# A change to a kernel

A Trainium2 kernel in raw Bass. Each change is traced through the code before it is run; then its result is given, and at the end why.

## The inputs

The reference program's inputs, by name, type and shape:

~~~text
x: float32 [8, 112, 512]
ctx_2048: float32 [8, 375, 512]
L0_xattn_q_w: float32 [512, 512]
L0_xattn_q_b: float32 [512]
L0_xattn_k_w: float32 [512, 512]
L0_xattn_k_b: float32 [512]
L0_xattn_v_w: float32 [512, 512]
L0_xattn_v_b: float32 [512]
L0_xattn_k_img_w: float32 [512, 512]
L0_xattn_k_img_b: float32 [512]
L0_xattn_v_img_w: float32 [512, 512]
L0_xattn_v_img_b: float32 [512]
L0_xattn_o_w: float32 [512, 512]
L0_xattn_o_b: float32 [512]
L0_xattn_norm_q_w: float32 [512]
L0_xattn_norm_k_w: float32 [512]
L0_xattn_norm_k_img_w: float32 [512]
L0_ffn_W1: float32 [8, 512, 1024]
L0_ffn_b1: float32 [8, 1024]
L0_ffn_W2: float32 [8, 1024, 1024]
L0_ffn_b2: float32 [8, 1024]
L0_ffn_W3: float32 [8, 1024, 512]
L0_ffn_b3: float32 [8, 512]
L0_ffn_Wg: float32 [512, 8]
L0_ffn_bg: float32 [8]
~~~

## The kernel

This version passes the check below. Parts that the changes do not touch are left out, as marked.

~~~python
from contextlib import ExitStack
import concourse.bass as bass
from concourse import mybir
F32 = mybir.dt.float32
F32R = mybir.dt.float32r
U32 = mybir.dt.uint32
I32 = mybir.dt.int32
ALU = mybir.AluOpType
ACT = mybir.ActivationFunctionType
AX = mybir.AxisListType
P = 128
B, L, D = 8, 112, 512
NC = D // P
NH, HD = 16, 32
IMG, KEYS = 257, 375
TXT = KEYS - IMG
IMGE = IMG + 1
KT = 3
TAIL = KEYS - 2 * P
TOK = L + KEYS
E, H = 8, 1024
T = B * L
BLOCK = 256
MAX_BLOCKS = (2 * T - E) // BLOCK + E
PIECE = 2048
PIECES = 8
LN_EPS, RMS_EPS = 1e-5, 1e-6
WQ, WKI, WK, WVI, WV, WO = range(6)
V_QB, V_KB, V_KIB, V_VB, V_VIB, V_NQ, V_NK, V_NKI = range(8)
SLOT = {n: i for i, n in enumerate(("xT", "q", "k0", "k1", "o", "k2", "k3", "v0", "ms", "v1", "rb", "v2"))}
FILL = {0: [("xT", 0, 1), ("q", 0, 6)], 1: [("q", 6, 16)], 2: [("k0", 0, 4)], 3: [("k0", 4, 8), ("k1", 0, 2)],
        4: [("o", 0, 2)], 5: [("o", 2, 4)], 6: [("k1", 2, 8)], 7: [("k2", 0, 4)],
        8: [("k2", 4, 8), ("k3", 0, 2)], 9: [("k3", 2, 8)], 10: [("v0", 0, 2)], 11: [("v0", 2, 4), ("ms", 0, 1)],
        12: [("v1", 0, 2), ("rb", 0, 1)], 13: [("v1", 2, 4)], 14: [("v2", 0, 2)], 15: [("v2", 2, 4)]}
GROUPS = {"k": 8, "x": 1, "q": 16, "o": 4, "v": 4, "m": 1, "r": 1}
STAGE_AT = {h: [n for n, lo, hi in f if hi == GROUPS[n[0]]] for h, f in FILL.items()}
CHUNKS = [range(0, 4), range(4, 8)] + [range(8 + 2 * i, 10 + 2 * i) for i in range(4)]
KEYS_AT = {13: 1, 14: 2, 15: 3}
LAG = 2
FIRST, LAST, DONE = 0, B - 1, B
def tile_use(name, b):
    i = SLOT[name]
    short = i - (i > SLOT["o"])
    if isinstance(b, int) and b <= FIRST:
        g = (b + 1) * (len(SLOT) - 1) + short
        return g % 3, g // 3
    if isinstance(b, int) and b >= LAST:
        g = 12 * LAST + 10 + (b - LAST)
        return g % 3, g // 3
    return (10 + i) % 3, 4 * b + (10 + i) // 3
AFTER = 12 * LAST + 12
ROWS = (MAX_BLOCKS + 1) * BLOCK // P
ZERO_STORES = 2 * -(-ROWS // B)
def cross_attention_moe(nc, x, ctxT, ctx_last, wT, vecs, o_b, wg, bg, experts, b12, b3, out):
    with ExitStack() as ctx:
        def sb(name, shape, dt=F32):
            return ctx.enter_context(nc.sbuf_tensor(name, shape, dt))
        def psum(name, shape):
            return ctx.enter_context(nc.psum_tensor(name, shape, F32))
        def sem(name):
            return ctx.enter_context(nc.semaphore(name))
        slots_d = nc.dram_tensor("slots_d", ((MAX_BLOCKS + 1) * BLOCK, D), F32).ap()
        y_d = nc.dram_tensor("y_d", (MAX_BLOCKS * BLOCK, D), F32).ap()
        x1_d = nc.dram_tensor("x1_d", (B, L, D), F32).ap()
        vlast_d = nc.dram_tensor("vlast_d", (B, D), F32).ap()
# ... lines 66 to 69 left out
        xb, xn, xr, x1 = sb("xb", [P, D]), sb("xn", [P, D]), sb("xr", [P, D]), sb("x1", [P, D])
# ... lines 71 to 81 left out
        st1, mv1, ve1, rs1 = sb("st1", [P, 6]), sb("mv1", [P, 2]), sb("ve1", [P, 1]), sb("rs1", [P, 1])
# ... lines 83 to 89 left out
        def part(n):
            off[0] += n
            return scr[:, off[0] - n:off[0]]
        kn = part(2 * NC * KEYS).rearrange("p (b c k) -> p b c k", b=2, c=NC)
        vn = part(2 * KT * D).rearrange("p (b t d) -> p b t d", b=2, t=KT)
        cr = part(NC * KEYS).rearrange("p (c k) -> p c k", c=NC)
# ... lines 96 to 108 left out
        cH = c2[:, 0:1500].rearrange("p (c k) -> p c k", c=NC)
        cL = c2[:, 1500:3000].rearrange("p (c k) -> p c k", c=NC)
# ... lines 111 to 132 left out
        EH = [w2[:, i * PIECE:(i + 1) * PIECE] for i in range(4)]
        EL = [w2[:, (4 + i) * PIECE:(5 + i) * PIECE] for i in range(4)]
# ... lines 135 to 140 left out
        tiles = psum("tiles", [P, 3, 512])
# ... lines 142 to 147 left out
        S = {n: sem(n) for n in (
# ... lines 149 to 159 left out
        tile_free = [sem(f"tile_free{i}") for i in range(3)]
# ... lines 161 to 165 left out
        def taken(eng, name, b):
            bank, cnt = tile_use(name, b)
            eng.wait_ge(tile_free[bank], cnt + 1)
        block = ctx.enter_context(nc.Block())
        def bodies(eng, body):
            body(-1, 1)
            body(FIRST, 0)
            with eng.Fori(0, (B - 2) // 2) as i:
                body(2 * i + 1, 1)
                body(2 * i + 2, 0)
            body(LAST, 1)
            body(DONE, 0)
        fixed = lambda b, v: isinstance(b, int) and b == v
        has_prep = lambda b: not (fixed(b, LAST) or fixed(b, DONE))
        has_tail = lambda b: not (fixed(b, -1) or fixed(b, FIRST))
        has_heads = lambda b: not (fixed(b, -1) or fixed(b, DONE))
        def split_ctx(act, n):
            act.wait_ge(S["c_in"], 16 * n)
            act.activation(cH, cr, ACT.Copy).then_inc(S["ch_done"], 1)
        @block.sync
        def _(sp):
            sp.dma_start(vec[:, :, :], vecs).then_inc(S["vec_in"], 16)
            order = (WQ, WKI, WK, WVI, WV, WO)
            for i, m in enumerate(order):
                if i >= 2:
                    sp.wait_ge(S["wh_done"], i - 1)
                    sp.wait_ge(S["wl_done"], i - 1)
                sp.dma_start(raw_w[i % 2], wT[m]).then_inc(wraw_in[i % 2], 16)
                if i == 0:
                    sp.dma_start(xb[0:L, :], x[0]).then_inc(S["x_in"], 16)
                if i == 1:
                    sp.dma_start(cr, ctxT[0]).then_inc(S["c_in"], 16)
                    sp.dma_start(xlT[:, :, :], ctx_last).then_inc(S["xl_in"], 16)
            sp.wait_ge(S["zeroed"], 1)
            zero = xn2[:, :, :].rearrange("p b d -> p (b d)")
# ... lines 201 to 206 left out
            def body(b, p):
                if has_prep(b):
                    if not isinstance(b, int) or b < LAST - 1:
                        sp.wait_ge(S["ch_done"], b + 2)
                        sp.wait_ge(S["cl_done"], b + 2)
                        sp.dma_start(cr, ctxT[bass.ds(b + 2, 1)].rearrange("a p c k -> (a p) c k")).then_inc(S["c_in"], 16)
                    sp.wait_ge(S["xn_done"], b + 2)
                    row = LAST if fixed(b, LAST - 1) else b + 2
                    sp.dma_start(xb[0:L, :], x[bass.ds(row, 1)].rearrange("a p d -> (a p) d")).then_inc(S["x_in"], 16)
                if fixed(b, -1):
                    sp.wait_ge(S["vlast_sb"], 1)
                    sp.dma_start(vlast_d, vlast).then_inc(S["vlast_out"], 16)
                    sp.wait_ge(S["vlast_out"], 16)
                if has_tail(b):
                    taken(sp, "o", b)
                    sp.dma_start(x1_d[bass.ds(b - 1, 1)].rearrange("a p d -> (a p) d"), x1[0:L, :]).then_inc(S["x1_stored"], 16)
                if has_heads(b):
                    sp.dma_start(xr[0:L, :], x[bass.ds(b, 1)].rearrange("a p d -> (a p) d")).then_inc(S["xr_in"], 16)
                if has_prep(b):
                    taken(sp, "v2", b)
                    sp.dma_start(vn[0:1, 1 - p, KT - 1, :], vlast_d[bass.ds(b + 1, 1), :]).then_inc(S["vrow_in"], 16)
            body(-1, 1)
            body(FIRST, 0)
            with sp.Fori(0, (B - 2) // 2 - 1) as i:
# ... lines 231 to 281 left out
        def _(pool):
# ... lines 283 to 291 left out
            pool.dma_start(b12s[:, :, :], b12).then_inc(S["small_in"], 16)
            pool.memset(rs1[:, :], 0.0).then_inc(S["consts"], 1)
            pool.wait_ge(S["consts"], 1)
            def rstd(b_count, mv, ve, rs, tag):
                pool.wait_ge(S[tag + "_mv"], b_count)
                pool.tensor_tensor(ve[0:L, :], mv[0:L, 1:2], lneps[0:L, :], ALU.add).then_inc(S[tag + "_var"], 1)
                pool.wait_ge(S[tag + "_var"], b_count)
                pool.tensor_tensor(rs[0:L, :], ve[0:L, :], mhalf[0:L, 0:1], ALU.pow).then_inc(S[tag + "_rstd"], 1)
            rstd(1, mv1, ve1, rs1, "ln1")
            def head_queries(b, p, c):
                pool.wait_ge(S["q_done"], b + 1)
                if not (fixed(b, 0) and c < 2):
                    pool.wait_ge(S["s_ready"], NH * b + 4 * (c - 1))
                pool.tensor_tensor(qz[:, c % 2, :, :], qn[:, p, c:c + 1, :].to_broadcast([P, 4, L]),
                                   rows_of[:, :].unsqueeze(2).to_broadcast([P, 4, L]), ALU.mult).then_inc(S["qz_done"], 1)
            def body(b, p):
                if has_heads(b):
                    head_queries(b, p, 1)
                if has_heads(b):
                    if fixed(b, FIRST):
                        pool.wait_ge(S["small_in"], 64)
                    pool.wait_ge(S["xr_in"], 16 * (b + 1))
                    pool.tensor_tensor(xr[0:L, :], xr[0:L, :], obr[0:L, :], ALU.add).then_inc(S["xr_ob"], 1)
                    head_queries(b, p, 2)
                if has_tail(b):
                    rstd(b, mv2, ve2, rs2, "ln2")
                if has_heads(b):
                    head_queries(b, p, 3)
                if has_prep(b):
                    n = b + 1
                    pool.wait_ge(S["squares"], (NC + 1) * n + 3)
                    pool.tensor_tensor(sq[:, 0, :], sq[:, 0, :], sq[:, 1, :], ALU.add).then_inc(S["sum_a"], 1)
                    rstd(b + 3, mv1, ve1, rs1, "ln1")
                    pool.wait_ge(S["squares"], (NC + 1) * (n + 1))
                    pool.tensor_tensor(sq[:, 2, :], sq[:, 2, :], sq[:, 3, :], ALU.add).then_inc(S["sum_a"], 1)
                    pool.wait_ge(S["sum_a"], 2 * (n + 1))
                    pool.tensor_tensor(sq[:, 0, :], sq[:, 0, :], sq[:, 2, :], ALU.add).then_inc(S["sum_b"], 1)
                    taken(pool, "ms", b)
                    pool.tensor_tensor(rr[:, :], msb[:, :], mhalf[:, :], ALU.pow).then_inc(S["r_done"], 1)
                    pool.wait_ge(S["r_done"], n + 1)
                    if fixed(b, -1):
                        pool.wait_ge(S["nq_done"], 3)
                    pool.tensor_tensor(diag.rearrange("p (t n) -> p t n", t=4), ident[:, :].unsqueeze(1).to_broadcast([P, 4, P]),
                                       rr[:, :].unsqueeze(2).to_broadcast([P, 4, P]), ALU.mult).then_inc(S["diag_done"], 1)
                    head_queries(b + 1, 1 - p, 0)
# ... lines 337 to 345 left out
            for b in range(B):
                if b >= 4:
                    pool.wait_ge(S["fin_b"], b - 3)
                for c in range(2):
                    pool.indirect_dma_start(
                        out=fin[b % 4][1 + c][0:L, :], out_offset=None, in_=y_d,
                        in_offset=bass.IndirectOffsetOnAxis(ap=slotu[0:L, c, b:b + 1], axis=0)).then_inc(fin_in[b % 4], 16)
        @block.scalar
        def _(act):
            for i, m in enumerate((WQ, WKI, WK, WVI, WV, WO)):
                act.wait_ge(wraw_in[i % 2], 16 * (i // 2 + 1))
                act.activation(wH(m), raw_w[i % 2], ACT.Copy).then_inc(S["wh_done"], 1)
                if i == 1:
                    split_ctx(act, 1)
                    act.wait_ge(S["xl_in"], 16)
                    act.activation(xl2[:, 0, :, :], xlT[:, :, :], ACT.Copy).then_inc(S["xlh"], 1)
            def stage(name, b, p):
                n = b + 1
                if name == "o":
                    return
                bank, cnt = tile_use(name, b)
                if name == "xT":
                    act.wait_ge(tile_ready[bank], cnt + 1)
                    act.activation(xs2[:, 0, :, :], tiles[:, bank, 0:NC * L].rearrange("p (c q) -> p c q", c=NC),
                                   ACT.Copy).then_inc(S["xh_done"], 1)
                if name in ("v0", "v1", "v2"):
                    t = int(name[1])
                    rows = P if t < 2 else TAIL
                    act.wait_ge(tile_ready[bank], cnt + 1)
                    act.activation(vn[0:rows, 1 - p, t, :], tiles[0:rows, bank, :], ACT.Copy).then_inc(tile_free[bank], 1)
                if name == "q":
                    taken(act, "q", b)
                    act.activation(sq[:, :, 0:L], qn[:, 1 - p, :, :], ACT.Square).then_inc(S["squares"], 1)
                if name[0] == "k":
                    taken(act, name, b)
                    c = int(name[1])
                    act.activation(sq[:, c, L:TOK], kn[:, 1 - p, c, :], ACT.Square).then_inc(S["squares"], 1)
            def weigh(b, p, h):
                s = h % 4
                act.wait_ge(S["max_done"], NH * b + h + 1)
                act.activation(probs[0:L, s, 0:IMG], scores[0:L, h % 2, 0:IMG], ACT.Exp,
                               bias=nmax[0:L, s, 0:1], accum_out=sums[0:L, s, 0:1])
                act.activation(probs[0:L, s, IMG:KEYS], scores[0:L, h % 2, IMG:KEYS], ACT.Exp,
                               bias=nmax[0:L, s, 1:2], accum_out=sums[0:L, s, 1:2]).then_inc(S["exp_done"], 1)
            def take_transposed(b, h):
                act.wait_ge(S["t_ready"], NH * b + h + 1)
                if not (fixed(b, 0) and h < 8):
                    act.wait_ge(S["pv_ready"], NC * b + h // 4 - 1)
                act.activation(probT[:, h % 8, :, :], ptb[:, h % 2, 0:KT * L].rearrange("p (t q) -> p t q", t=KT),
                               ACT.Copy).then_inc(S["pt_done"], 1)
            def take_attended(b, g):
                act.wait_ge(S["pv_ready"], NC * b + g + 1)
                act.activation(a2[:, 0, g, :], pvb[:, 0:L], ACT.Identity, bias=vbias[:, g:g + 1]).then_inc(S["ah_done"], 1)
            def body(b, p):
                for h in range(NH):
                    if h == 0 and has_prep(b):
                        stage("xT", b, p)
                        if not fixed(b, -1):
                            split_ctx(act, b + 2)
                    if has_heads(b):
                        weigh(b, p, h)
                    if h < LAG:
                        if has_tail(b):
                            take_transposed(b - 1, NH - LAG + h)
                    elif has_heads(b):
                        take_transposed(b, h - LAG)
                    if h == 2 and has_tail(b):
                        take_attended(b - 1, 3)
                    if h in (6, 10, 14) and has_heads(b):
                        take_attended(b, (h - 6) // 4)
                    for name in STAGE_AT[h]:
                        if name != "xT" and has_prep(b):
                            stage(name, b, p)
                    if fixed(b, -1) and h == 15:
                        act.wait_ge(S["vlast_mm"], 1)
                        act.activation(vlast, pvb[0:B, :], ACT.Copy).then_inc(S["vlast_sb"], 1)
                        act.wait_ge(S["vbias_done"], 1)
            bodies(act, body)
            for b in range(B):
# ... lines 425 to 428 left out
                act.activation(xt[:, b % 2, :, :], tiles[:, g % 3, 0:NC * L].rearrange("p (c q) -> p c q", c=NC),
                               ACT.Copy).then_inc(tile_free[g % 3], 1)
            act.wait_ge(S["route"], 3)
            act.activation(ex[0:L], lg[0:L], ACT.Exp).then_inc(S["g_exp"], 1)
            act.wait_ge(S["slots_done"], 1)
            e = act.value_load(ebi[0:1, 0:1], min_val=0, max_val=E - 1)
            def convert(use, slot):
                act.wait_ge(raw_in[slot], 16 * (use + 1))
                act.activation(EH[slot], raw[slot], ACT.Copy).then_inc(S["eh_done"], 1)
            def split_input(j):
                act.wait_ge(S["xT_ready"], j + 1)
                act.activation(xTH, xTb[:, :, :].rearrange("p b (c n) -> p (b c) n", n=BLOCK), ACT.Copy).then_inc(S["xTh_done"], 1)
# ... lines 441 to 465 left out
        def _(dve):
# ... lines 467 to 473 left out
            dve.wait_ge(S["vec_in"], 16)
            dve.tensor_scalar(nq[:, :], vec[:, V_NQ, :], float(HD) ** -0.5, None, ALU.mult).then_inc(S["nq_done"], 1)
            dve.tensor_tensor(vbias[:, :], vec[:, V_VB, :], vec[:, V_VIB, :], ALU.add).then_inc(S["vbias_done"], 1)
            def split_ctx_low(n):
                dve.wait_ge(S["ch_done"], n)
                dve.tensor_tensor(cL, cr, cH.bitcast(F32), ALU.subtract).then_inc(S["cl_done"], 1)
            def ln_stats(count, src, st, mv, tag):
                dve.bn_stats(st[0:L, :], src[0:L, :]).then_inc(S[tag + "_stats"], 1)
                dve.wait_ge(S[tag + "_stats"], count)
                dve.sem_inc(S["aggr"], 1)
                dve.bn_aggr(mv[0:L, :], st[0:L, :]).then_inc(S[tag + "_mv"], 1)
            def ln_apply(count, dst, src, mv, rs, tag, done):
                dve.wait_ge(S[tag + "_rstd"], count)
                dve.tensor_scalar(dst, src[0:L, :], mv[0:L, 0:1], rs[0:L, 0:1], ALU.subtract, ALU.mult).then_inc(S[done], 1)
            dve.wait_ge(S["x_in"], 16)
            ln_stats(1, xb, st1, mv1, "ln1")
            for i, m in enumerate((WQ, WKI, WK, WVI, WV, WO)):
                dve.wait_ge(S["wh_done"], i + 1)
                dve.tensor_tensor(wL(m), raw_w[i % 2], wH(m).bitcast(F32), ALU.subtract).then_inc(S["wl_done"], 1)
                if i == 0:
                    ln_apply(1, xn[0:L, :], xb, mv1, rs1, "ln1", "xn_done")
                if i == 1:
                    split_ctx_low(1)
                    dve.wait_ge(S["xlh"], 1)
                    dve.tensor_tensor(xl2[:, 1, :, :], xlT[:, :, :], xl2[:, 0, :, :].bitcast(F32), ALU.subtract).then_inc(S["xll"], 1)
            dve.wait_ge(S["wl_done"], 6)
            dve.memset(probs[:, :, KEYS:KT * P], 0.0)
            def normalise_keys(tile, p, c):
                k = kn[:, 1 - p, c, :]
                dve.scalar_tensor_tensor(k[:, 0:IMG], k[:, 0:IMG], vec[:, V_NKI, c:c + 1], tile[:, L:L + IMG], ALU.mult, ALU.mult)
                dve.scalar_tensor_tensor(k[:, IMG:KEYS], k[:, IMG:KEYS], vec[:, V_NK, c:c + 1], tile[:, L + IMG:TOK],
                                         ALU.mult, ALU.mult).then_inc(S["k_done"], 1)
            def stage(name, b, p):
                n = b + 1
                bank, cnt = tile_use(name, b)
                tile = tiles[:, bank, :]
                if name in ("v0", "v1", "v2"):
                    return
                if name == "o":
                    dve.wait_ge(tile_ready[bank], cnt + 1)
                    dve.wait_ge(S["xr_ob"], b)
                    dve.tensor_tensor(x1[0:L, :], tile[0:L, :], xr[0:L, :], ALU.add).then_inc(tile_free[bank], 1)
                    dve.wait_ge(tile_free[bank], cnt + 1)
                    ln_stats(b, x1, st2, mv2, "ln2")
                    return
                if name == "rb":
                    dve.wait_ge(tile_ready[bank], cnt + 1)
                    for c in range(NC):
                        q = qn[:, 1 - p, c, :]
                        last = dve.scalar_tensor_tensor(q, q, nq[:, c:c + 1], tile[:, 0:L], ALU.mult, ALU.mult)
                    last.then_inc(S["q_done"], 1)
                    normalise_keys(tile, p, 0)
                    return
                if name == "xT":
                    dve.wait_ge(S["xh_done"], n + 1)
                    dve.tensor_tensor(xs2[:, 1, :, :], tile[:, 0:NC * L].rearrange("p (c q) -> p c q", c=NC),
                                      xs2[:, 0, :, :].bitcast(F32), ALU.subtract).then_inc(tile_free[bank], 1)
                    return
                dve.wait_ge(tile_ready[bank], cnt + 1)
                if name == "q":
                    dve.tensor_tensor(qn[:, 1 - p, :, :], tile[:, 0:NC * L].rearrange("p (c q) -> p c q", c=NC),
                                      vec[:, V_QB, :].unsqueeze(2).to_broadcast([P, NC, L]), ALU.add).then_inc(tile_free[bank], 1)
                elif name == "ms":
                    dve.tensor_scalar(msb[:, :], tile[:, 0:4], 1.0 / D, RMS_EPS, ALU.mult, ALU.add).then_inc(tile_free[bank], 1)
                else:
                    c = int(name[1])
                    dve.tensor_scalar(kn[:, 1 - p, c, 0:IMG], tile[:, 0:IMG], vec[:, V_KIB, c:c + 1], None, ALU.add)
                    dve.tensor_scalar(kn[:, 1 - p, c, IMG:KEYS], tile[:, IMGE:IMGE + TXT], vec[:, V_KB, c:c + 1], None,
                                      ALU.add).then_inc(tile_free[bank], 1)
            def maxima(b, h):
                dve.wait_ge(S["s_ready"], NH * b + h + 1)
                dve.tensor_reduce(nmax[0:L, h % 4, 0:1], scores[0:L, h % 2, 0:IMG], AX.X, ALU.max, negate=True)
                dve.tensor_reduce(nmax[0:L, h % 4, 1:2], scores[0:L, h % 2, IMG:KEYS], AX.X, ALU.max, negate=True).then_inc(S["max_done"], 1)
            def normalise(b, h):
                s = h % 4
                dve.wait_ge(S["exp_done"], NH * b + h + 1)
                dve.reciprocal(rsum[0:L, s, :], sums[0:L, s, :]).then_inc(S["rsum_done"], 1)
                dve.wait_ge(S["rsum_done"], NH * b + h + 1)
                dve.tensor_scalar(probs[0:L, s, 0:IMG], probs[0:L, s, 0:IMG], rsum[0:L, s, 0:1], None, ALU.mult)
                dve.tensor_scalar(probs[0:L, s, IMG:KEYS], probs[0:L, s, IMG:KEYS], rsum[0:L, s, 1:2], None,
                                  ALU.mult).then_inc(S["p_ready"], 1)
            def attended_low(b, g):
                dve.wait_ge(S["ah_done"], NC * b + g + 1)
                dve.scalar_tensor_tensor(a2[:, 1, g, :], pvb[:, 0:L], vbias[:, g:g + 1], a2[:, 0, g, :].bitcast(F32),
                                         ALU.add, ALU.subtract).then_inc(S["al_done"], 1)
            def body(b, p):
                for h in range(NH):
                    if h == 0 and has_prep(b):
                        stage("xT", b, p)
                    if has_heads(b):
                        maxima(b, h)
                    if h == 0:
                        if has_tail(b):
                            normalise(b - 1, NH - 1)
                    elif has_heads(b):
                        normalise(b, h - 1)
                    if h == 2 and has_tail(b):
                        attended_low(b - 1, 3)
                    if h in (6, 10, 14) and has_heads(b):
                        attended_low(b, (h - 6) // 4)
                    if h == 0 and has_prep(b) and not fixed(b, -1):
                        split_ctx_low(b + 2)
                    if h == 7 and has_prep(b):
                        dve.wait_ge(S["x_in"], 16 * (b + 3))
                        ln_stats(b + 3, xb, st1, mv1, "ln1")
                    if h == 11 and has_prep(b):
                        ln_apply(b + 3, xn[0:L, :], xb, mv1, rs1, "ln1", "xn_done")
                    for name in STAGE_AT[h]:
                        if (name == "o" and has_tail(b)) or (name not in ("o", "xT") and has_prep(b)):
                            stage(name, b, p)
                    if h in KEYS_AT and has_prep(b):
                        c = KEYS_AT[h]
                        normalise_keys(tiles[:, tile_use("rb", b)[0], :], p, c)
                        if c == NC - 1:
                            dve.wait_ge(S["k_done"], NC * (b + 2))
                            dve.sem_inc(tile_free[tile_use("rb", b)[0]], 1)
                    if h == 7 and has_tail(b):
                        if fixed(b, LAST) or fixed(b, DONE):
                            dst = xn2[0:L, b - 1, :]
                        else:
                            dst = xn2[0:L, bass.ds(b - 1, 1), :].rearrange("p a d -> p (a d)")
                            dve.wait_ge(S["zero_stored"], 16 * ZERO_STORES)
                        ln_apply(b, dst, x1, mv2, rs2, "ln2", "xn2_done")
                    if h == NH - 1 and has_tail(b):
                        dve.wait_ge(S["x1_stored"], 16 * b)
            bodies(dve, body)
            steps = [0]
            def after(ins):
                steps[0] += 1
                ins.then_inc(S["route"], 1)
                dve.wait_ge(S["route"], steps[0])
# ... lines 605 to 656 left out
            def convert(q, slot):
                dve.wait_ge(S["eh_done"], q + 1)
                dve.tensor_tensor(EL[slot], raw[slot], EH[slot].bitcast(F32), ALU.subtract).then_inc(S["el_done"], 1)
            def split_input(j):
                dve.wait_ge(S["xTh_done"], j + 1)
                dve.tensor_tensor(xTL, xTb[:, :, :].rearrange("p b (c n) -> p (b c) n", n=BLOCK), xTH.bitcast(F32), ALU.subtract).then_inc(S["xTl_done"], 1)
# ... lines 663 to 693 left out
        def _(pe):
            def three(out, wh, wl, xh, xl, start, stop):
                pe.matmul(out, wh, xh, start=start, stop=False)
                pe.matmul(out, wh, xl, start=False, stop=False)
                return pe.matmul(out, wl, xh, start=False, stop=stop)
            def stage(name, lo, hi, b, p):
                n = b + 1
                bank, cnt = tile_use(name, b)
                tile = tiles[:, bank, :]
                if lo == 0:
                    pe.wait_ge(tile_free[bank], cnt)
                if name == "xT":
                    pe.wait_ge(S["xn_done"], n + 1)
                    for c in range(NC):
                        mm = pe.transpose(tile[:, c * L:(c + 1) * L], xn[0:L, c * P:(c + 1) * P], ident[0:L, 0:L])
                elif name == "q":
                    if lo == 0:
                        taken(pe, "xT", b)
                    wh, wl = wv(WQ)
                    for i in range(lo, hi):
                        o, c = i // NC, i % NC
                        mm = three(tile[:, o * L:(o + 1) * L], wh[:, c, o * P:(o + 1) * P], wl[:, c, o * P:(o + 1) * P],
                                   xs2[:, 0, c, :], xs2[:, 1, c, :], c == 0, c == NC - 1)
                elif name[0] == "k":
                    o = int(name[1])
                    if lo == 0:
                        pe.wait_ge(S["cl_done"], n + 1)
                    for i in range(lo, hi):
                        c = i % NC
                        m, at, cols, to = ((WKI, 0, IMGE, 0), (WK, IMG, TXT, IMGE))[i // NC]
                        wh, wl = wv(m)
                        mm = three(tile[:, to:to + cols], wh[:, c, o * P:(o + 1) * P], wl[:, c, o * P:(o + 1) * P],
                                   cH[:, c, at:at + cols], cL[:, c, at:at + cols], c == 0, c == NC - 1)
                elif name[0] == "v":
                    t = int(name[1])
                    rows = P if t < 2 else TAIL
                    wh, wl = wv(WVI if t < 2 else WV)
                    for c in range(lo, hi):
                        ch, cl = cH[:, c, t * P:t * P + rows], cL[:, c, t * P:t * P + rows]
                        pe.matmul(tile[0:rows, :], ch, wh[:, c, :], start=(c == 0), stop=False)
                        pe.matmul(tile[0:rows, :], ch, wl[:, c, :], start=False, stop=False)
                        mm = pe.matmul(tile[0:rows, :], cl, wh[:, c, :], start=False, stop=(c == NC - 1))
                elif name == "ms":
                    pe.wait_ge(S["sum_b"], n + 1)
                    for t in range(4):
                        mm = pe.matmul(tile[:, t:t + 1], ssum[:, t * P:(t + 1) * P], ones[:, 0:1], start=True, stop=True)
                elif name == "rb":
                    pe.wait_ge(S["diag_done"], n + 1)
                    mm = pe.matmul(tile[:, :], ones[:, :], diag, start=True, stop=True)
                elif name == "o":
                    if lo == 0:
                        pe.wait_ge(S["al_done"], NC * b)
                    wh, wl = wv(WO)
                    for c in range(lo, hi):
                        pe.matmul(tile[0:L, :], a2[:, 0, c, :], wh[:, c, :], start=(c == 0), stop=False)
                        pe.matmul(tile[0:L, :], a2[:, 0, c, :], wl[:, c, :], start=False, stop=False)
                        mm = pe.matmul(tile[0:L, :], a2[:, 1, c, :], wh[:, c, :], start=False, stop=(c == NC - 1))
                if hi == GROUPS[name[0]]:
                    mm.then_inc(tile_ready[bank], 1)
            def score(b, p, h):
                if h % 4 == 0:
                    pe.wait_ge(S["qz_done"], NC * b + h // 4 + 1)
                    pe.wait_ge(S["k_done"], NC * b + h // 4 + 1)
                if not (fixed(b, 0) and h < 2):
                    pe.wait_ge(S["exp_done"], NH * b + h - 1)
                pe.matmul(scores[0:L, h % 2, 0:KEYS], qz[:, (h // 4) % 2, h % 4, :], kn[:, p, h // 4, :], start=True, stop=True).then_inc(S["s_ready"], 1)
            def transpose(b, h):
                pe.wait_ge(S["p_ready"], NH * b + h + 1)
                if not (fixed(b, 0) and h < 2):
                    pe.wait_ge(S["pt_done"], NH * b + h - 1)
                for t in range(KT):
                    mm = pe.transpose(ptb[:, h % 2, t * L:(t + 1) * L], probs[0:L, h % 4, t * P:(t + 1) * P], ident[0:L, 0:L])
                mm.then_inc(S["t_ready"], 1)
            def attend(b, p, g):
                pe.wait_ge(S["pt_done"], NH * b + 4 * g + 4)
                if g == 0:
                    pe.wait_ge(S["vrow_in"], 16 * (b + 1))
                pe.wait_ge(S["al_done"], NC * b + g)
                for t in range(KT):
                    rows = P if t < 2 else TAIL
                    for i in range(4):
                        h = 4 * g + i
                        mm = pe.matmul(pvb[HD * i:HD * i + HD, 0:L], vn[0:rows, p, t, HD * h:HD * h + HD],
                                       probT[0:rows, h % 8, t, :], start=(t == 0), stop=(t == KT - 1))
                mm.then_inc(S["pv_ready"], 1)
            def body(b, p):
                if fixed(b, -1):
                    pe.wait_ge(S["nq_done"], 3)
                    pe.wait_ge(S["wl_done"], 1)
                for h in range(NH):
                    if h == 0 and has_prep(b):
                        stage("xT", 0, 1, b, p)
                    if has_heads(b):
                        score(b, p, h)
                    if h < LAG:
                        if has_tail(b):
                            transpose(b - 1, NH - LAG + h)
                    elif has_heads(b):
                        transpose(b, h - LAG)
                    for name, lo, hi in FILL[h]:
                        if (name == "o" and has_tail(b)) or (name not in ("o", "xT") and has_prep(b)):
                            if fixed(b, -1) and (name, lo) == ("k0", 0):
                                pe.wait_ge(S["wl_done"], 3)
                            if fixed(b, -1) and (name, lo) == ("v0", 0):
                                pe.wait_ge(S["wl_done"], 5)
                            stage(name, lo, hi, b, p)
                    if h == 2 and has_tail(b):
                        attend(b - 1, 1 - p, 3)
                    if h in (6, 10, 14) and has_heads(b):
                        attend(b, p, (h - 6) // 4)
                if fixed(b, -1):
                    pe.wait_ge(S["xll"], 1)
                    pe.wait_ge(S["wl_done"], 6)
                    wh, wl = wv(WVI)
                    for c in range(NC):
                        pe.matmul(pvb[0:B, :], xl2[:, 0, c, :], wh[:, c, :], start=(c == 0), stop=False)
                        pe.matmul(pvb[0:B, :], xl2[:, 0, c, :], wl[:, c, :], start=False, stop=False)
                        mm = pe.matmul(pvb[0:B, :], xl2[:, 1, c, :], wh[:, c, :], start=False, stop=(c == NC - 1))
                    mm.then_inc(S["vlast_mm"], 1)
                    pe.wait_ge(S["vlast_sb"], 1)
            bodies(pe, body)
            pe.wait_ge(S["small_in"], 64)
            def gate_in(b):
                g = AFTER + b
                pe.wait_ge(S["xn2_done"], b + 1)
                pe.wait_ge(tile_free[g % 3], g // 3)
                for c in range(NC):
                    mm = pe.transpose(tiles[:, g % 3, c * L:(c + 1) * L], xn2[0:L, b, c * P:(c + 1) * P], ident[0:L, 0:L])
                mm.then_inc(tile_ready[g % 3], 1)
            def gate(b):
                g = AFTER + b
                pe.wait_ge(tile_free[g % 3], g // 3 + 1)
                for c in range(NC):
                    mm = pe.matmul(scores[0:L, 0, b * E:(b + 1) * E], xt[:, b % 2, c, :], wgs[:, c, :], start=(c == 0), stop=(c == NC - 1))
                mm.then_inc(S["gate_ready"], 1)
# ... lines 829 to 837 left out
            def turn(j):
                pe.wait_ge(S["xs_in"], 16 * (j + 1))
                pe.wait_ge(S["xTl_done"], j)
                for c in range(NC):
                    for t in range(2):
                        mm = pe.transpose(xTb[:, c // 2, (c % 2) * BLOCK + t * P:(c % 2) * BLOCK + (t + 1) * P],
                                          xs[:, t, c * P:(c + 1) * P], ident[:, :])
                mm.then_inc(S["xT_ready"], 1)
# ... lines 846 to 881 left out
def kernel(**inputs):
# ... lines 883 to 888 left out
    def col(v):
        return v.reshape(NC, P).T
    def wt(w):
        return w.T.reshape(NC, P, D).transpose(1, 0, 2).reshape(P, NC * D)
# ... lines 893 to 913 left out
    for i, v in enumerate(ins):
        v = _np.ascontiguousarray(v)
        arrays[f"in_{i}_dram"] = v
        args.append(nc.dram_tensor(f"in_{i}_dram", v.shape, _mybir.dt.from_np(v.dtype), kind="ExternalInput").ap())
    args.append(nc.dram_tensor("out_0_dram", (B, L, D), _mybir.dt.float32, kind="ExternalOutput").ap())
# ... lines 919 to 922 left out
~~~

## The check

Each version is built for the chip and then run in the instruction-level simulator with its race detector on. The run must end, and the outputs must be finite and agree with the reference within bounds. A version can fail by a data race, a semaphore race, a deadlock, NaN or inf, wrong values, a read of memory that it has not written, or a refusal by the build. The simulator fills memory that was never written with NaN and refuses most reads of bytes that still belong to an earlier tile.

## Change 1, to the kernel above

~~~diff
--- before.py
+++ after.py
@@ -27,28 +27,32 @@
 LN_EPS, RMS_EPS = 1e-5, 1e-6
 WQ, WKI, WK, WVI, WV, WO = range(6)
 V_QB, V_KB, V_KIB, V_VB, V_VIB, V_NQ, V_NK, V_NKI = range(8)
-SLOT = {n: i for i, n in enumerate(("xT", "q", "k0", "k1", "o", "k2", "k3", "v0", "ms", "v1", "rb", "v2"))}
-FILL = {0: [("xT", 0, 1), ("q", 0, 6)], 1: [("q", 6, 16)], 2: [("k0", 0, 4)], 3: [("k0", 4, 8), ("k1", 0, 2)],
-        4: [("o", 0, 2)], 5: [("o", 2, 4)], 6: [("k1", 2, 8)], 7: [("k2", 0, 4)],
-        8: [("k2", 4, 8), ("k3", 0, 2)], 9: [("k3", 2, 8)], 10: [("v0", 0, 2)], 11: [("v0", 2, 4), ("ms", 0, 1)],
-        12: [("v1", 0, 2), ("rb", 0, 1)], 13: [("v1", 2, 4)], 14: [("v2", 0, 2)], 15: [("v2", 2, 4)]}
+SLOT = {n: i for i, n in enumerate(("v2", "k0", "k1", "o", "xT", "q", "k2", "k3", "v0", "ms", "v1", "rb"))}
+FILL = {0: [("v2", 0, 2)], 1: [("v2", 2, 4)], 2: [("k0", 0, 5)], 3: [("k0", 5, 8), ("k1", 0, 2)],
+        4: [("o", 0, 2), ("xT", 0, 1), ("k1", 2, 3)], 5: [("o", 2, 4), ("k1", 3, 4)], 6: [("k1", 4, 8), ("q", 0, 1)],
+        7: [("q", 1, 6)], 8: [("q", 6, 11)], 9: [("q", 11, 16)], 10: [("k2", 0, 5)], 11: [("k2", 5, 8), ("k3", 0, 2)],
+        12: [("k3", 2, 8)], 13: [("v0", 0, 3), ("ms", 0, 1)], 14: [("v0", 3, 4), ("v1", 0, 1), ("rb", 0, 1), ("v1", 1, 2)],
+        15: [("v1", 2, 4)]}
 GROUPS = {"k": 8, "x": 1, "q": 16, "o": 4, "v": 4, "m": 1, "r": 1}
 STAGE_AT = {h: [n for n, lo, hi in f if hi == GROUPS[n[0]]] for h, f in FILL.items()}
 CHUNKS = [range(0, 4), range(4, 8)] + [range(8 + 2 * i, 10 + 2 * i) for i in range(4)]
-KEYS_AT = {13: 1, 14: 2, 15: 3}
+KEYS_AT = {15: (1, 0), 0: (2, -1), 1: (3, -1)}
 LAG = 2
 FIRST, LAST, DONE = 0, B - 1, B
 def tile_use(name, b):
     i = SLOT[name]
-    short = i - (i > SLOT["o"])
-    if isinstance(b, int) and b <= FIRST:
-        g = (b + 1) * (len(SLOT) - 1) + short
-        return g % 3, g // 3
-    if isinstance(b, int) and b >= LAST:
-        g = 12 * LAST + 10 + (b - LAST)
-        return g % 3, g // 3
-    return (10 + i) % 3, 4 * b + (10 + i) // 3
+    before_o = i - (i > SLOT["o"])
+    if isinstance(b, int) and b < FIRST:
+        g = before_o - 1
+    elif isinstance(b, int) and b == FIRST:
+        g = len(SLOT) - 2 + before_o
+    elif isinstance(b, int) and b >= LAST:
+        g = 12 * LAST + 9 + {"v2": 0, "o": b - LAST + 1}[name]
+    else:
+        return (9 + i) % 3, 4 * b + (9 + i) // 3
+    return g % 3, g // 3
 AFTER = 12 * LAST + 12
+PARTS = (slice(0, 2 * P), slice(2 * P, KEYS))
 ROWS = (MAX_BLOCKS + 1) * BLOCK // P
 ZERO_STORES = 2 * -(-ROWS // B)
 def cross_attention_moe(nc, x, ctxT, ctx_last, wT, vecs, o_b, wg, bg, experts, b12, b3, out):
@@ -179,22 +183,23 @@
         has_prep = lambda b: not (fixed(b, LAST) or fixed(b, DONE))
         has_tail = lambda b: not (fixed(b, -1) or fixed(b, FIRST))
         has_heads = lambda b: not (fixed(b, -1) or fixed(b, DONE))
-        def split_ctx(act, n):
+        has = lambda name, b: {"o": has_tail, "v2": has_heads}.get(name, has_prep)(b)
+        def split_ctx(act, n, i):
             act.wait_ge(S["c_in"], 16 * n)
-            act.activation(cH, cr, ACT.Copy).then_inc(S["ch_done"], 1)
+            act.activation(cH[:, :, PARTS[i]], cr[:, :, PARTS[i]], ACT.Copy).then_inc(S["ch_done"], 1)
         @block.sync
         def _(sp):
             sp.dma_start(vec[:, :, :], vecs).then_inc(S["vec_in"], 16)
-            order = (WQ, WKI, WK, WVI, WV, WO)
+            order = (WKI, WK, WQ, WVI, WV, WO)
             for i, m in enumerate(order):
                 if i >= 2:
                     sp.wait_ge(S["wh_done"], i - 1)
                     sp.wait_ge(S["wl_done"], i - 1)
                 sp.dma_start(raw_w[i % 2], wT[m]).then_inc(wraw_in[i % 2], 16)
                 if i == 0:
+                    sp.dma_start(cr, ctxT[0]).then_inc(S["c_in"], 16)
+                if i == 1:
                     sp.dma_start(xb[0:L, :], x[0]).then_inc(S["x_in"], 16)
-                if i == 1:
-                    sp.dma_start(cr, ctxT[0]).then_inc(S["c_in"], 16)
                     sp.dma_start(xlT[:, :, :], ctx_last).then_inc(S["xl_in"], 16)
             sp.wait_ge(S["zeroed"], 1)
             zero = xn2[:, :, :].rearrange("p b d -> p (b d)")
@@ -207,24 +212,23 @@
             def body(b, p):
                 if has_prep(b):
                     if not isinstance(b, int) or b < LAST - 1:
-                        sp.wait_ge(S["ch_done"], b + 2)
-                        sp.wait_ge(S["cl_done"], b + 2)
+                        sp.wait_ge(S["ch_done"], 2 * (b + 2))
+                        sp.wait_ge(S["cl_done"], 2 * (b + 2))
                         sp.dma_start(cr, ctxT[bass.ds(b + 2, 1)].rearrange("a p c k -> (a p) c k")).then_inc(S["c_in"], 16)
-                    sp.wait_ge(S["xn_done"], b + 2)
-                    row = LAST if fixed(b, LAST - 1) else b + 2
-                    sp.dma_start(xb[0:L, :], x[bass.ds(row, 1)].rearrange("a p d -> (a p) d")).then_inc(S["x_in"], 16)
+                        sp.wait_ge(S["xn_done"], b + 2)
+                        sp.dma_start(xb[0:L, :], x[bass.ds(b + 2, 1)].rearrange("a p d -> (a p) d")).then_inc(S["x_in"], 16)
                 if fixed(b, -1):
                     sp.wait_ge(S["vlast_sb"], 1)
                     sp.dma_start(vlast_d, vlast).then_inc(S["vlast_out"], 16)
                     sp.wait_ge(S["vlast_out"], 16)
+                if has_heads(b):
+                    taken(sp, "v2", b)
+                    sp.dma_start(vn[0:1, p, KT - 1, :], vlast_d[bass.ds(b, 1), :]).then_inc(S["vrow_in"], 16)
                 if has_tail(b):
                     taken(sp, "o", b)
                     sp.dma_start(x1_d[bass.ds(b - 1, 1)].rearrange("a p d -> (a p) d"), x1[0:L, :]).then_inc(S["x1_stored"], 16)
                 if has_heads(b):
                     sp.dma_start(xr[0:L, :], x[bass.ds(b, 1)].rearrange("a p d -> (a p) d")).then_inc(S["xr_in"], 16)
-                if has_prep(b):
-                    taken(sp, "v2", b)
-                    sp.dma_start(vn[0:1, 1 - p, KT - 1, :], vlast_d[bass.ds(b + 1, 1), :]).then_inc(S["vrow_in"], 16)
             body(-1, 1)
             body(FIRST, 0)
             with sp.Fori(0, (B - 2) // 2 - 1) as i:
@@ -297,7 +301,6 @@
                 pool.tensor_tensor(ve[0:L, :], mv[0:L, 1:2], lneps[0:L, :], ALU.add).then_inc(S[tag + "_var"], 1)
                 pool.wait_ge(S[tag + "_var"], b_count)
                 pool.tensor_tensor(rs[0:L, :], ve[0:L, :], mhalf[0:L, 0:1], ALU.pow).then_inc(S[tag + "_rstd"], 1)
-            rstd(1, mv1, ve1, rs1, "ln1")
             def head_queries(b, p, c):
                 pool.wait_ge(S["q_done"], b + 1)
                 if not (fixed(b, 0) and c < 2):
@@ -307,6 +310,8 @@
             def body(b, p):
                 if has_heads(b):
                     head_queries(b, p, 1)
+                if has_prep(b):
+                    rstd(b + 2, mv1, ve1, rs1, "ln1")
                 if has_heads(b):
                     if fixed(b, FIRST):
                         pool.wait_ge(S["small_in"], 64)
@@ -321,7 +326,6 @@
                     n = b + 1
                     pool.wait_ge(S["squares"], (NC + 1) * n + 3)
                     pool.tensor_tensor(sq[:, 0, :], sq[:, 0, :], sq[:, 1, :], ALU.add).then_inc(S["sum_a"], 1)
-                    rstd(b + 3, mv1, ve1, rs1, "ln1")
                     pool.wait_ge(S["squares"], (NC + 1) * (n + 1))
                     pool.tensor_tensor(sq[:, 2, :], sq[:, 2, :], sq[:, 3, :], ALU.add).then_inc(S["sum_a"], 1)
                     pool.wait_ge(S["sum_a"], 2 * (n + 1))
@@ -352,11 +356,13 @@
                         in_offset=bass.IndirectOffsetOnAxis(ap=slotu[0:L, c, b:b + 1], axis=0)).then_inc(fin_in[b % 4], 16)
         @block.scalar
         def _(act):
-            for i, m in enumerate((WQ, WKI, WK, WVI, WV, WO)):
+            for i, m in enumerate((WKI, WK, WQ, WVI, WV, WO)):
                 act.wait_ge(wraw_in[i % 2], 16 * (i // 2 + 1))
                 act.activation(wH(m), raw_w[i % 2], ACT.Copy).then_inc(S["wh_done"], 1)
+                if i == 0:
+                    split_ctx(act, 1, 0)
+                    split_ctx(act, 1, 1)
                 if i == 1:
-                    split_ctx(act, 1)
                     act.wait_ge(S["xl_in"], 16)
                     act.activation(xl2[:, 0, :, :], xlT[:, :, :], ACT.Copy).then_inc(S["xlh"], 1)
             def stage(name, b, p):
@@ -372,7 +378,7 @@
                     t = int(name[1])
                     rows = P if t < 2 else TAIL
                     act.wait_ge(tile_ready[bank], cnt + 1)
-                    act.activation(vn[0:rows, 1 - p, t, :], tiles[0:rows, bank, :], ACT.Copy).then_inc(tile_free[bank], 1)
+                    act.activation(vn[0:rows, p if t == 2 else 1 - p, t, :], tiles[0:rows, bank, :], ACT.Copy).then_inc(tile_free[bank], 1)
                 if name == "q":
                     taken(act, "q", b)
                     act.activation(sq[:, :, 0:L], qn[:, 1 - p, :, :], ACT.Square).then_inc(S["squares"], 1)
@@ -398,10 +404,8 @@
                 act.activation(a2[:, 0, g, :], pvb[:, 0:L], ACT.Identity, bias=vbias[:, g:g + 1]).then_inc(S["ah_done"], 1)
             def body(b, p):
                 for h in range(NH):
-                    if h == 0 and has_prep(b):
-                        stage("xT", b, p)
-                        if not fixed(b, -1):
-                            split_ctx(act, b + 2)
+                    if h == 0 and has_prep(b) and not fixed(b, -1):
+                        split_ctx(act, b + 2, 0)
                     if has_heads(b):
                         weigh(b, p, h)
                     if h < LAG:
@@ -414,8 +418,10 @@
                     if h in (6, 10, 14) and has_heads(b):
                         take_attended(b, (h - 6) // 4)
                     for name in STAGE_AT[h]:
-                        if name != "xT" and has_prep(b):
+                        if has(name, b):
                             stage(name, b, p)
+                    if h == 1 and has_prep(b) and not fixed(b, -1):
+                        split_ctx(act, b + 2, 1)
                     if fixed(b, -1) and h == 15:
                         act.wait_ge(S["vlast_mm"], 1)
                         act.activation(vlast, pvb[0:B, :], ACT.Copy).then_inc(S["vlast_sb"], 1)
@@ -474,9 +480,9 @@
             dve.wait_ge(S["vec_in"], 16)
             dve.tensor_scalar(nq[:, :], vec[:, V_NQ, :], float(HD) ** -0.5, None, ALU.mult).then_inc(S["nq_done"], 1)
             dve.tensor_tensor(vbias[:, :], vec[:, V_VB, :], vec[:, V_VIB, :], ALU.add).then_inc(S["vbias_done"], 1)
-            def split_ctx_low(n):
-                dve.wait_ge(S["ch_done"], n)
-                dve.tensor_tensor(cL, cr, cH.bitcast(F32), ALU.subtract).then_inc(S["cl_done"], 1)
+            def split_ctx_low(n, i):
+                dve.wait_ge(S["ch_done"], 2 * n - 1 + i)
+                dve.tensor_tensor(cL[:, :, PARTS[i]], cr[:, :, PARTS[i]], cH[:, :, PARTS[i]].bitcast(F32), ALU.subtract).then_inc(S["cl_done"], 1)
             def ln_stats(count, src, st, mv, tag):
                 dve.bn_stats(st[0:L, :], src[0:L, :]).then_inc(S[tag + "_stats"], 1)
                 dve.wait_ge(S[tag + "_stats"], count)
@@ -485,21 +491,19 @@
             def ln_apply(count, dst, src, mv, rs, tag, done):
                 dve.wait_ge(S[tag + "_rstd"], count)
                 dve.tensor_scalar(dst, src[0:L, :], mv[0:L, 0:1], rs[0:L, 0:1], ALU.subtract, ALU.mult).then_inc(S[done], 1)
-            dve.wait_ge(S["x_in"], 16)
-            ln_stats(1, xb, st1, mv1, "ln1")
-            for i, m in enumerate((WQ, WKI, WK, WVI, WV, WO)):
+            for i, m in enumerate((WKI, WK, WQ, WVI, WV, WO)):
                 dve.wait_ge(S["wh_done"], i + 1)
                 dve.tensor_tensor(wL(m), raw_w[i % 2], wH(m).bitcast(F32), ALU.subtract).then_inc(S["wl_done"], 1)
                 if i == 0:
-                    ln_apply(1, xn[0:L, :], xb, mv1, rs1, "ln1", "xn_done")
+                    split_ctx_low(1, 0)
+                    split_ctx_low(1, 1)
                 if i == 1:
-                    split_ctx_low(1)
                     dve.wait_ge(S["xlh"], 1)
                     dve.tensor_tensor(xl2[:, 1, :, :], xlT[:, :, :], xl2[:, 0, :, :].bitcast(F32), ALU.subtract).then_inc(S["xll"], 1)
             dve.wait_ge(S["wl_done"], 6)
             dve.memset(probs[:, :, KEYS:KT * P], 0.0)
             def normalise_keys(tile, p, c):
-                k = kn[:, 1 - p, c, :]
+                k = kn[:, p, c, :]
                 dve.scalar_tensor_tensor(k[:, 0:IMG], k[:, 0:IMG], vec[:, V_NKI, c:c + 1], tile[:, L:L + IMG], ALU.mult, ALU.mult)
                 dve.scalar_tensor_tensor(k[:, IMG:KEYS], k[:, IMG:KEYS], vec[:, V_NK, c:c + 1], tile[:, L + IMG:TOK],
                                          ALU.mult, ALU.mult).then_inc(S["k_done"], 1)
@@ -522,7 +526,7 @@
                         q = qn[:, 1 - p, c, :]
                         last = dve.scalar_tensor_tensor(q, q, nq[:, c:c + 1], tile[:, 0:L], ALU.mult, ALU.mult)
                     last.then_inc(S["q_done"], 1)
-                    normalise_keys(tile, p, 0)
+                    normalise_keys(tile, 1 - p, 0)
                     return
                 if name == "xT":
                     dve.wait_ge(S["xh_done"], n + 1)
@@ -558,8 +562,6 @@
                                          ALU.add, ALU.subtract).then_inc(S["al_done"], 1)
             def body(b, p):
                 for h in range(NH):
-                    if h == 0 and has_prep(b):
-                        stage("xT", b, p)
                     if has_heads(b):
                         maxima(b, h)
                     if h == 0:
@@ -571,22 +573,23 @@
                         attended_low(b - 1, 3)
                     if h in (6, 10, 14) and has_heads(b):
                         attended_low(b, (h - 6) // 4)
-                    if h == 0 and has_prep(b) and not fixed(b, -1):
-                        split_ctx_low(b + 2)
-                    if h == 7 and has_prep(b):
-                        dve.wait_ge(S["x_in"], 16 * (b + 3))
-                        ln_stats(b + 3, xb, st1, mv1, "ln1")
-                    if h == 11 and has_prep(b):
-                        ln_apply(b + 3, xn[0:L, :], xb, mv1, rs1, "ln1", "xn_done")
+                    if h in (0, 2) and has_prep(b) and not fixed(b, -1):
+                        split_ctx_low(b + 2, h // 2)
+                    if h in KEYS_AT and (has_prep if h == 15 else has_heads)(b):
+                        c, step = KEYS_AT[h]
+                        bank = tile_use("rb", b + step)[0]
+                        normalise_keys(tiles[:, bank, :], p if step else 1 - p, c)
+                        if c == NC - 1:
+                            dve.wait_ge(S["k_done"], NC * (b + 1))
+                            dve.sem_inc(tile_free[bank], 1)
+                    if h == 1 and has_prep(b):
+                        dve.wait_ge(S["x_in"], 16 * (b + 2))
+                        ln_stats(b + 2, xb, st1, mv1, "ln1")
+                    if h == 3 and has_prep(b):
+                        ln_apply(b + 2, xn[0:L, :], xb, mv1, rs1, "ln1", "xn_done")
                     for name in STAGE_AT[h]:
-                        if (name == "o" and has_tail(b)) or (name not in ("o", "xT") and has_prep(b)):
+                        if has(name, b):
                             stage(name, b, p)
-                    if h in KEYS_AT and has_prep(b):
-                        c = KEYS_AT[h]
-                        normalise_keys(tiles[:, tile_use("rb", b)[0], :], p, c)
-                        if c == NC - 1:
-                            dve.wait_ge(S["k_done"], NC * (b + 2))
-                            dve.sem_inc(tile_free[tile_use("rb", b)[0]], 1)
                     if h == 7 and has_tail(b):
                         if fixed(b, LAST) or fixed(b, DONE):
                             dst = xn2[0:L, b - 1, :]
@@ -717,7 +720,7 @@
                 elif name[0] == "k":
                     o = int(name[1])
                     if lo == 0:
-                        pe.wait_ge(S["cl_done"], n + 1)
+                        pe.wait_ge(S["cl_done"], 2 * (n + 1))
                     for i in range(lo, hi):
                         c = i % NC
                         m, at, cols, to = ((WKI, 0, IMGE, 0), (WK, IMG, TXT, IMGE))[i // NC]
@@ -781,8 +784,6 @@
                     pe.wait_ge(S["nq_done"], 3)
                     pe.wait_ge(S["wl_done"], 1)
                 for h in range(NH):
-                    if h == 0 and has_prep(b):
-                        stage("xT", 0, 1, b, p)
                     if has_heads(b):
                         score(b, p, h)
                     if h < LAG:
@@ -791,8 +792,10 @@
                     elif has_heads(b):
                         transpose(b, h - LAG)
                     for name, lo, hi in FILL[h]:
-                        if (name == "o" and has_tail(b)) or (name not in ("o", "xT") and has_prep(b)):
-                            if fixed(b, -1) and (name, lo) == ("k0", 0):
+                        if has(name, b):
+                            if fixed(b, -1) and name == "k0" and hi > 4 and lo < 5:
+                                pe.wait_ge(S["wl_done"], 2)
+                            if fixed(b, -1) and (name, lo) == ("q", 0):
                                 pe.wait_ge(S["wl_done"], 3)
                             if fixed(b, -1) and (name, lo) == ("v0", 0):
                                 pe.wait_ge(S["wl_done"], 5)
~~~

### Trace

1. Hunks in order:
 - Constants: `SLOT`, `FILL`, `KEYS_AT` and `tile_use` reordered, `PARTS` added. Touches the three `tiles` banks, `tile_ready`, `tile_free`.
 - `has` added; `split_ctx` works in two column parts; `ch_done` now counts two per batch.
 - SP: weight order WKI, WK, WQ; `cr` loaded before `xb`; `cr` and `xb` reload waits; the v2 row DMA moves to the body of its own batch.
 - Pool: `rstd(..., "ln1")` moves to early in the body, count b+2.
 - ACT: weight order; split parts at h=0 and h=1; v2 goes to `vn[..., p, ...]`; xT staged at h=4.
 - DVE: `split_ctx_low` in parts at h=0 and h=2; `normalise_keys` takes the buffer index; keys 2 and 3 move to h=0 and h=1 of the next body; ln1 stats at h=1, apply at h=3.
 - PE: `cl_done` wait doubled; xT taken from FILL; `wl_done` waits 2 and 3 for k0 and q.

2. Tile numbering. b=-1 has k0 to rb without o and v2: k0 g=0, k1 1, xT 2, q 3, k2 4, k3 5, v0 6, ms 7, v1 8, rb 9. b=0: v2 10, k0 11, k1 12, xT 13, q 14, k2 15, k3 16, v0 17, ms 18, v1 19, rb 20. b=1: v2 = 12+9 = 21, up to rb 32. b=6 ends at 92. LAST: v2 93, o 94; DONE: o 95; `AFTER` = 96. The numbers are contiguous with no gap.

3. Does the startup weight order hold? `wl_done` 1 is WKI, 2 WK, 3 WQ. k0 (0,5) includes i=4, which uses WK, and the wait for 2 precedes it. q waits for 3; v0 waits for 5, which covers WVI. v2 first runs at b=0, after the b=-1 `wl_done` 6 wait. Closed.

4. Context parts. ACT part 0 (columns 0..255) at h=0 of body b follows its v1 stage of body b-1, which waited `tile_ready` behind all k, v0 and v1 reads. v2 reads columns 256..374; part 1 is issued after ACT's v2 stage waited `tile_ready`. DVE waits `2 * n - 1 + i`: for n=2, that is 3 and then 4. SP reloads `cr` at `ch_done` and `cl_done` 2(b+2), so 2 at b=-1. k0 waits `cl_done` 2(n+1). Closed.

5. LayerNorm 1. At b=-1, SP's `x_in` is 16; DVE h=1 waits 16, Pool does rstd(1), DVE h=3 applies, and PE xT waits `xn_done` 1 at h=4. SP reloads `xb` only after `xn_done` 1. At b=0 the counts are 32 and 2. Closed.

6. Keys. Body -1 normalises c=0 at h=14 and c=1 at h=15; body 0 does c=2 at h=0 and c=3 at h=1 on `kn[:, p]`, the buffer written as `1 - p` in body -1. `k_done` reaches 4, the awaited NC*(0+1), then rb's bank 0 is freed. The next user of bank 0 is k1 of b=0, g=12, count 4: it needs g=9 freed, and v2 and k0 sit in banks 1 and 2. No cycle there.

7. Square sums. ACT increments `squares` in the order k0, k1, q, k2, k3. Pool's wait of 5n+3 covers k0, k1 and q; 5(n+1) covers the rest. The next k0 square follows k0's tile, which PE fills after rb, hence after `diag_done` and `sum_b`. Closed.

8. Bank reuse inside one h where PE also attends. PE's order at each h is score, transpose, the FILL pieces, then `if h in (6, 10, 14) and has_heads(b): attend(...)`. ACT's order is weigh, take_transposed, `take_attended(b, (h - 6) // 4)`, then the `STAGE_AT[h]` stages. Question: does a FILL piece at h=6, 10 or 14 need a tile released by a stage of that same h? Both ACT and DVE put the attended step ahead of their stages.

9. h=14, b=0. FILL[14] is v0 (3,4), v1 (0,1), rb (0,1), v1 (1,2). v0 is g=17: bank 2, count 5. rb is g=20: bank 2, count 6. On rb, lo==0, PE executes `pe.wait_ge(tile_free[bank], cnt)` with bank 2, value 6. The sixth release of bank 2 is v0's, and v0 becomes ready only at h=14 because its hi of 4 is reached there. So `STAGE_AT[14]` = [v0, rb], and ACT releases v0 at its own h=14.

10. Before that stage, ACT runs `take_attended(0, 2)`, which waits `pv_ready` >= 4*0+2+1 = 3. PE has issued attend(0,0) at h=6 and attend(0,1) at h=10, so the semaphore is at 2. The third increment is in attend(0, 0, 2), which PE places after FILL[14], behind the rb wait.

11. Is another increment possible? `vlast` uses `vlast_mm`, not `pv_ready`. `tile_free[2]` after g=14 (q) stands at 5; DVE's h=14 stage for v0 returns at once (`if name in ("v0", "v1", "v2"): return`). A `dve.sem_inc` on `tile_free` belongs to rb's bank and came at h=1 for g=9 in bank 0. DVE meanwhile stands at `attended_low(0, 2)`, waiting for `ah_done` 3 from ACT. The cycle PE → ACT → PE is complete. Semaphore waits block a queue's following work: ACT is strict FIFO by the Trainium skill's TensorE page, and that page's PE reordering pulls only LDWEIGHTS ahead, so the attend matmuls cannot overtake rb.

12. Why the body at b=-1 does not meet it: `has_heads(-1)` is false, so ACT goes straight to v0's stage; v0 g=6 is released in bank 0, and rb g=9 proceeds. In the version before, v0 finished at h=11 and rb began at h=12, where no attended step stands between them.

13. Is b=0 reached? PE waits on the way there: q at h=6 of b=0 is g=14, bank 2, whose previous tile k0 g=11 was staged at h=3; xT g=13 is freed by DVE at h=4. k2 g=15 follows k1 g=12, freed at h=6; k3 g=16 follows xT; v0 g=17 follows q, freed at h=9; ms g=18 follows k2, freed at h=11; v1 g=19 follows k3, freed at h=12. None waits on a later PE instruction.

14. h=6 at b=1 has the same shape: k1 g=23 and q g=26 share bank 2, k1 completes in FILL[6], DVE releases it after `attended_low(b, 0)`, which depends on attend(b, p, 0) after the FILL. This second cycle would be met later. h=10 starts k2 at g=27, whose bank held xT at g=24; xT is released at h=4, so nothing is there.

15. Weighing: numbering, context parts, keys and LayerNorm close. Some SP and setup lines are left out, but every line of the h=14 cycle is printed, and it depends on no timing. The expectation is a stop in batch 0 at h=14: PE at rb's `tile_free[2]` >= 6, ACT at `pv_ready` >= 3, DVE at `ah_done` >= 3. No race was found ahead of it.

Verdict before the run: it deadlocks (chance of passing: 3 in 100).

### Result

The version deadlocked.

~~~text
DeadlockException: Deadlock detected!
simulate(): machine quiescent with 23 timeline(s) still parked — deadlock:
  core 0 I-107: parked on SemWait { wait: SyncWait { sync_type: semaphore, id: 121, ant_name: Some("ch_done"), wait_mode: sem_ge_reg, wait_value: None, wait_reg: Some("SP_tmp_104") }, receive_overhead_ns: 0 }
  core 0 I-1938: parked on SemWait { wait: SyncWait { sync_type: semaphore, id: 154, ant_name: Some("ah_done"), wait_mode: sem_ge_imm, wait_value: Some(3), wait_reg: None }, receive_overhead_ns: 7 }
  core 0 I-3554: parked on SemWait { wait: SyncWait { sync_type: semaphore, id: 185, ant_name: Some("tile_free2"), wait_mode: sem_ge_imm, wait_value: Some(6), wait_reg: None }, receive_overhead_ns: 12 }
[cut]
~~~

## Trying a fix

Steps 8 to 11 found this fault: `tile_free2` at 6 is PE's wait for `rb`, and `ah_done` at 3 is DVE's; the printed part omits ACT's `pv_ready`. The PE must attend before its fill. Besides step 14's case at `h` 6, `k0` at `h` 2 awaits `cl_done` behind `attended_low(b - 1, 3)`.

~~~diff
--- before.py
+++ after.py
@@ -792,4 +792,8 @@
                     elif has_heads(b):
                         transpose(b, h - LAG)
+                    if h == 2 and has_tail(b):
+                        attend(b - 1, 1 - p, 3)
+                    if h in (6, 10, 14) and has_heads(b):
+                        attend(b, p, (h - 6) // 4)
                     for name, lo, hi in FILL[h]:
                         if has(name, b):
@@ -801,8 +805,4 @@
                                 pe.wait_ge(S["wl_done"], 5)
                             stage(name, lo, hi, b, p)
-                    if h == 2 and has_tail(b):
-                        attend(b - 1, 1 - p, 3)
-                    if h in (6, 10, 14) and has_heads(b):
-                        attend(b, p, (h - 6) // 4)
                 if fixed(b, -1):
                     pe.wait_ge(S["xll"], 1)
~~~

Each `attend` now needs only transposes copied by ACT one `h` earlier, plus an older `al_done` and the row DMA. ACT and DVE can then pass their attended steps and release `v0`, `k1` and the context part that PE's fill awaits. Semaphore counts and space are unchanged, and `o` still reads `a2` before the next group overwrites it. The remaining risk is a race in later batches or a count in the left-out lines, hidden so far by the early stop. Chance of passing: 83 in 100.

The patched version passed the check.

The run confirms that the patched version passes; it was not run on a chip. The patch cures the stop at `h` 14; its `h` 2 and `h` 6 parts, right by recount, had no run of their own. "The PE must attend before its fill" is too strong: a `FILL` that ends `v0` a slot earlier also breaks the `h` 14 cycle. The patch gives up starting the fill ahead of `attend`, at `h` 10 without need.

## Why change 1 failed

The code decides this case: a PE wait must not depend on a release that itself needs a later PE instruction. The kernel before the change had the same `attend` order, but finished `v0` at h=11, began `rb` at h=12 and issued the whole context split at h=0. A chip would hang too: the Trainium skill's page on debugging hangs names unsatisfiable semaphore waits as a cause (not run).

The trace in hindsight. The forecast was right, and steps 9 to 11 decided it. Step 4's "Closed", repeated in step 15, is false: in batch 1 at h=2, `k0` waits for `cl_done` 6, while DVE's second part stands behind `attended_low(0, 3)`, which needs the `attend` after that fill. Step 8 asked only about h=6, 10 and 14.

Step 14 is false in "whose bank held xT at g=24; xT is released at h=4": in batch 1, g=24 is `o` and xT is g=25, so k2 at g=27 follows `o`, released by DVE at h=5. Its conclusion for h=10 stands. Its cycle of k1 g=23 and q g=26 recounts correctly (`tile_free[2]` >= 8), but "would be met later" does not hold, since the h=2 cycle of that batch comes first. The failing run reached neither; the patched version's `attend` order removes both. Step 15 admits left-out SP and setup lines, none of which enters these cycles.

To carry over. When a change reorders work among in-order queues, check each place where one queue waits for a release or a count from another, whether for a reused bank or a split operand: neither the signal nor any step ahead of it on the signalling queue may need, directly or through a third queue, work that the waiting queue issues after the wait.
